# A change to a kernel

A Trainium2 kernel in raw Bass. Each change is traced through the code before it is run; then its result is given, and at the end why.

## The inputs

The reference program's inputs, by name, type and shape:

~~~text
x: float32 [64, 256, 256]
adj: int32 [64, 256, 256]
L0_gnn_W1: float32 [256, 256]
L0_gnn_a1: float32 [512, 1]
L0_gnn_W2: float32 [256, 256]
L0_gnn_a2: float32 [512, 1]
L0_gnn_w_ff1: float32 [256, 1024]
L0_gnn_b_ff1: float32 [1024]
L0_gnn_w_ff2: float32 [1024, 256]
L0_gnn_b_ff2: float32 [256]
L0_gnn_g_ln1: float32 [256]
L0_gnn_b_ln1: float32 [256]
L0_gnn_g_ln2: float32 [256]
L0_gnn_b_ln2: float32 [256]
L1_gnn_Wq: float32 [256, 256]
L1_gnn_bq: float32 [256]
L1_gnn_Wk: float32 [256, 256]
L1_gnn_bk: float32 [256]
L1_gnn_Wv: float32 [4, 256, 256]
L1_gnn_bv: float32 [4, 256]
L1_gnn_Wo: float32 [256, 256]
L1_gnn_bo: float32 [256]
L1_gnn_W1: float32 [256, 1024]
L1_gnn_b1: float32 [1024]
L1_gnn_W2: float32 [1024, 256]
L1_gnn_b2: float32 [256]
L1_gnn_g1: float32 [256]
L1_gnn_beta1: float32 [256]
L1_gnn_g2: float32 [256]
L1_gnn_beta2: float32 [256]
~~~

## The kernel

This version passes the check below. Parts that the changes do not touch are left out, as marked.

~~~python
import concourse.bass as bass
from concourse import mybir
from contextlib import ExitStack
class Event:
    def __init__(self, sem, per_graph):
        self.sem, self.per_graph = sem, per_graph
    def __call__(self, g, n):
        return self.sem, g * self.per_graph + n
def adj_seq_kernel(nc: bass.Bass, x, xT, adjT, p0, p1, out):
    f32, f32r, i32 = mybir.dt.float32, mybir.dt.float32r, mybir.dt.int32
    ALU, ACT, AX = mybir.AluOpType, mybir.ActivationFunctionType, mybir.AxisListType
    B, N, D = x.shape
    P = 128
    C = D // P
    assert N == D == C * P
    U = p0["w_ff1"].shape[1]
    UC = U // P
    R = p1["Wv"].shape[0]
    RA = 2
    XR = R - RA + 1
    H = 8
    DH = D // H
    HG = P // DH
    SCALE = 1.0 / float(DH) ** 0.5
    ALPHA, NEG, EPS = 0.2, -9000000000000000.0, 1e-5
    WE = D + 2
    ctx = ExitStack()
    with ctx:
        def sb(name, shape, dt=f32, c=ctx):
            return c.enter_context(nc.sbuf_tensor(name, shape, dt))
        def pair(name, shape, c=ctx):
            return sb(name + "_hi", shape, f32r, c), sb(name + "_lo", shape, f32r, c)
        def staged_pair(name, full_name, shape):
            hi, first = sb(name + "_hi", shape, f32r), ExitStack()
            full = sb(full_name, shape, f32, first)
            first.close()
            return (hi, sb(name + "_lo", shape, f32r)), full
        def ps(name, shape):
            return ctx.enter_context(nc.psum_tensor(name, shape, f32))
        def event(name, per_graph):
            return Event(ctx.enter_context(nc.semaphore(name)), per_graph)
        def value(t):
            return (t if isinstance(t, bass.AP) else t[:]).bitcast(f32)
        gat_w = [pair(f"gat_w{l}", [P, C, WE]) for l in range(2)]
        up_w = [pair(f"up_w{l}", [P, C, U]) for l in range(2)]
        down_w = [pair(f"down_w{l}", [P, UC, D]) for l in range(2)]
        q_w, k_w, o_w = pair("q_w", [P, C, D]), pair("k_w", [P, C, D]), sb("o_w", [P, C, D])
        v_w = pair("v_w", [P, C, R * D])
# ... lines 49 to 52 left out
        shift_col = [sb(f"shift_col{n}", [P, C]) for n in range(3)]
        up_bias = [sb(f"up_bias{l}", [P, UC]) for l in range(2)]
        qk_bias = sb("qk_bias", [P, 2, C])
        ident = sb("ident", [P, P])
# ... lines 57 to 61 left out
        raw_up = [sb(f"raw_up{l}", [P, C, U], c=raw_ctx) for l in range(2)]
        raw_down = [sb(f"raw_down{l}", [P, UC, D], c=raw_ctx) for l in range(2)]
        raw_qk = [sb(f"raw_{n}", [P, C, D], c=raw_ctx) for n in "qk"]
        raw_v = sb("raw_v", [P, C, R * D], c=raw_ctx)
        raw_next = [sb(f"raw_next{n}", [P, D], c=raw_ctx) for n in range(3)]
        raw_ctx.close()
        prob = [sb(f"prob{hg}", [P, HG, C, N]) for hg in range(2)]
        masked = sb("masked", [P, 2, HG, C * N])
        hid, hid_full = staged_pair("hid", "hid_full", [P, UC, N])
        v_sb = sb("v_sb", [P, C, R * D])
        ao, rec_rows, rec_wide = sb("ao", [P, C, N]), sb("rec_rows", [P, C, N]), sb("rec_wide", [P, 2, C, P])
# ... lines 73 to 91 left out
        more_flag = sb("more_flag", [1, 1], i32)
        s_least = sb("s_least", [P, 2 * HG * C])
        s_sum, s_rec = sb("s_sum", [P, 2 * HG * C]), sb("s_rec", [P, 2 * HG * C])
        ps_g = ps("ps_g", [P, 2, 512])
        ps_f = ps("ps_f", [P, 1, 512])
        ps_ao = ps("ps_ao", [P, 1, 512])
        ps1 = ps("ps1", [P, 4, 512])
        prep_a = event("prep_a", 0)
        prep_v = event("prep_v", 0)
# ... lines 101 to 117 left out
        h1_hi, h1_lo = event("h1_hi", 1), event("h1_lo", 1)
        ysum = [event(f"ysum{n}", 1) for n in range(4)]
        stat_set = [event(f"stat_set{n}", 2) for n in range(4)]
        mv_set = [event(f"mv_set{n}", 2) for n in range(4)]
# ... lines 122 to 127 left out
        hT_lo = [event(f"hT_lo{n}", 1) for n in range(3)]
        up_done = [event(f"up_done{l}", UC // 2) for l in range(2)]
        hid_set = [event(f"hid_set{l}", UC) for l in range(2)]
        hid_hi = [event(f"hid_hi{l}", UC // 2) for l in range(2)]
        hid_lo = [event(f"hid_lo{l}", UC // 2) for l in range(2)]
        down_done = [event(f"down_done{l}", 1) for l in range(2)]
        adj_top_set, adj_reaches_set = event("adj_top_set", 1), event("adj_reaches_set", 1)
# ... lines 135 to 140 left out
        s_least_set = event("s_least_set", 4)
        prob_set = event("prob_set", 4 * HG)
        s_rec_set, rec_wide_set = event("s_rec_set", 4), event("rec_wide_set", 2)
        prob_turned = event("prob_turned", 2 * HG)
        probT_set = event("probT_set", 2 * HG)
        masked_set, masked_more_set = event("masked_set", 4), event("masked_more_set", 4 * XR)
        outside_set = event("outside_set", 4)
# ... lines 148 to 151 left out
        def sp_features(sp, g):
            if not isinstance(g, int) or g > 0:
                sp.wait_ge(*wh_done(g - 1, 4))
            sp.dma_start(xT_in[:], xT[g].rearrange("(k p) n -> p k n", p=P)).then_inc(xT_loaded.sem, 16)
        def sp_edges0(sp, g):
            if not isinstance(g, int) or g > 0:
                sp.wait_ge(*g_least_set(g - 1, 4))
            sp.dma_start(adj0_in[:], adjT[g].rearrange("(k p) n -> p k n", p=P)).then_inc(adj0_loaded.sem, 16)
        def sp_nodes(sp, g):
            if not isinstance(g, int) or g > 0:
                sp.wait_ge(*turned[0](g - 1, 1))
                sp.wait_ge(*res_set[0](g - 1, 1))
            sp.dma_start(norm[0][:], x[g].rearrange("(k p) n -> p k n", p=P)).then_inc(x_loaded.sem, 16)
        def sp_edges1(sp, g):
            if not isinstance(g, int) or g > 0:
                sp.wait_ge(*masked_set(g - 1, 4))
                sp.wait_ge(*masked_more_set(g - 1, 4 * XR))
            sp.dma_start(adj1_in[:], adjT[g].rearrange("(k p) n -> p k n", p=P)).then_inc(adj1_loaded.sem, 16)
        def sp_store(sp, g):
            sp.wait_ge(*res_set[3](g, 2))
            sp.dma_start(out[g].rearrange("(k p) n -> p k n", p=P), norm[3][:]).then_inc(stored.sem, 16)
        def sp_body(sp, t, gat, att1, ff1):
            if gat:
                sp_features(sp, t + 3)
                sp_edges0(sp, t + 3)
                sp_nodes(sp, t + 3)
            if att1:
                sp_edges1(sp, t + 1)
            if ff1:
                sp_store(sp, t - 1)
        def product(ps_out, left, right, first, last):
            nc.tensor.matmul(ps_out, left[0], right[0], start=first, stop=False)
            nc.tensor.matmul(ps_out, left[0], right[1], start=False, stop=False)
            return nc.tensor.matmul(ps_out, left[1], right[0], start=False, stop=last)
        more = {}
        def cut(halves, *index):
            return tuple(h[(slice(None), *index)] for h in halves)
        def nodes(c):
            return slice(c * P, (c + 1) * P)
        WH1 = slice(WE, WE + P)
        def pe_gat_rows(pe, g, l):
            if l == 0:
                pe.wait_ge(*x_hi(g, 1))
                pe.wait_ge(*x_lo(g, 1))
                if not isinstance(g, int) or g > 0:
                    pe.wait_ge(*hT_lo[0](g - 1, 1))
            else:
                pe.wait_ge(*h1_hi(g, 1))
                pe.wait_ge(*h1_lo(g, 1))
            for k in range(C):
                last = product(ps_g[:, 0, 0:WE], cut(gT, k, nodes(0)), cut(gat_w[l], k), k == 0, k == C - 1)
            last.then_inc(wh_done.sem, 1)
        def pe_gat_cols(pe, g, l):
            for k in range(C):
                last = product(ps_g[:, 1, 0:WE], cut(gT, k, nodes(1)), cut(gat_w[l], k), k == 0, k == C - 1)
            last.then_inc(wh_done.sem, 1)
        def pe_gat_wh1(pe, g, l):
            pe.wait_ge(*wh12_set(g, l + 1))
            for i in range(C):
                last = nc.tensor.transpose(ps_g[:, i, WH1], wh12[:, i, 1:2].broadcast_to([P, P]), ident[:])
            last.then_inc(wh1_done.sem, 1)
        def pe_gat_mix(pe, g, l):
            pe.wait_ge(*wh_lo(g, l + 1))
            pe.wait_ge(*att_lo(g, 2 * l + 2))
            left, right = (wh, att_s) if l == 0 else (att_s, wh)
            for i in range(C):
                for k in range(C):
                    last = product(ps_g[:, 0, i * 256:(i + 1) * 256], cut(left, k, nodes(i)), cut(right, k),
                                   k == 0, k == C - 1)
            last.then_inc(mix_done.sem, 1)
        turn_bank = [ps_g[:, 1, :], ps_f[:, 0, :], ps_ao[:, 0, :]]
        def pe_turn(pe, g, n):
            pe.wait_ge(*norm_set[n](g, 2))
            for i in range(C):
                for f in range(C):
                    last = nc.tensor.transpose(turn_bank[n][:, f * N + i * P:f * N + (i + 1) * P],
                                               norm[n][:, i, nodes(f)], ident[:])
            last.then_inc(turned[n].sem, 1)
        ff_in = [0, 2]
        def pe_up(pe, g, l, m):
            if m == 0:
                pe.wait_ge(*hT_hi[ff_in[l]](g, 1))
                pe.wait_ge(*hT_lo[ff_in[l]](g, 1))
                if l == 1 and (not isinstance(g, int) or g < B - 2):
                    pe.wait_ge(*hT_lo[1](g + 2, 1))
                elif l == 1 and g > 0:
                    pe.wait_ge(*ysum[3](g - 1, 1))
                if l == 0 and (not isinstance(g, int) or g > 2):
                    pe.wait_ge(*ysum[3](g - 3, 1))
            else:
                pe.wait_ge(*hid_set[l](g, 2 * m))
            for u in range(2):
                for k in range(C):
                    last = product(ps_f[:, 0, u * N:(u + 1) * N], cut(up_w[l], k, nodes(2 * m + u)),
                                   cut(hT[ff_in[l]], k), k == 0, k == C - 1)
            last.then_inc(up_done[l].sem, 1)
        def pe_down(pe, g, l, i, half):
            if i == 0 and half == 0:
                pe.wait_ge(*hid_set[l](g, UC))
            for k in range(half * UC // 2, (half + 1) * UC // 2):
                if i == 0 and k % 2 == 0:
                    pe.wait_ge(*hid_lo[l](g, k // 2 + 1))
                last = product(ps_f[:, 0, i * D:(i + 1) * D], cut(hid, k, nodes(i)), cut(down_w[l], k),
                               k == 0, k == UC - 1)
            if i == C - 1 and half == 1:
                last.then_inc(down_done[l].sem, 1)
        def pe_qk(pe, g):
            pe.wait_ge(*hT_hi[1](g, 1))
            pe.wait_ge(*hT_lo[1](g, 1))
            if not isinstance(g, int) or g > 0:
                pe.wait_ge(*probT_set(g - 1, HG + 2))
            for b, w in enumerate((q_w, k_w)):
                for c in range(C):
                    for k in range(C):
                        last = product(ps1[:, b, c * N:(c + 1) * N], cut(w, k, nodes(c)), cut(hT[1], k),
                                       k == 0, k == C - 1)
                last.then_inc(qk_done.sem, 1)
        V_PARTS = [(0, 0), (1, 0), (0, 1), (1, 1)]
        def v_product(g, n):
            j, rr = V_PARTS[n]
            for k in range(C):
                last = product(ps_ao[:, 0, :], cut(hT[1], k, nodes(j)), cut(v_w, k, slice(rr * 512, rr * 512 + 512)),
                               k == 0, k == C - 1)
            return last
        def pe_reach(pe, g):
            pe.wait_ge(*adj_reaches_set(g, 1))
            if not isinstance(g, int) or g > 0:
                pe.wait_ge(*hT_lo[2](g - 1, 1))
            nc.tensor.matmul(ps_ao[0:1, 0, 0:1], adj_reaches[:], adj_reaches[:], start=True,
                             stop=True).then_inc(reach_counted.sem, 1)
        def pe_v(pe, g, n):
            if n == 0:
                pe.wait_ge(*flag_set(g, 1))
            if n:
                pe.wait_ge(*v_set(g, n))
            v_product(g, n).then_inc(v_done.sem, 1)
        def pe_flag(pe, g):
            pe.wait_ge(*flag_set(g, 1))
            pe.sem_inc(gate_t.sem, 1)
            more["pe"] = pe.value_load(more_flag[0:1, 0:1])
        def pe_v_more(pe, g):
            with pe.If(more["pe"] > 0):
                for n in range(2):
                    pe.wait_ge(*(v_more_set(g, 1) if n else v_set(g, 2)))
                    v_product(g, 2 + n).then_inc(v_more_done.sem, 1)
            with pe.Else():
                pe.sem_inc(v_more_done.sem, 2)
        def pe_scores(pe, g, hg):
            if hg == 0:
                pe.wait_ge(*qk_set(g, 4))
                if not isinstance(g, int) or g > 0:
                    pe.wait_ge(*probT_set(g - 1, 2 * HG))
            else:
                pe.wait_ge(*probT_set(g, HG))
            for i in range(C):
                for h in range(HG):
                    rows = slice(h * DH, (h + 1) * DH)
                    last = nc.tensor.matmul(ps1[:, h, i * N:(i + 1) * N], qk[rows, 0, hg, nodes(i)],
                                            qk[rows, 1, hg, :], start=True, stop=True)
            last.then_inc(s_done.sem, 1)
        def pe_prob_turn(pe, g, hg, m):
            for h in (2 * m, 2 * m + 1):
                if h % 2 == 0:
                    pe.wait_ge(*prob_set(g, C * (hg * HG + h + 2)))
                for i in range(C):
                    for j in range(C):
                        last = nc.tensor.transpose(ps1[:, h, j * N + i * P:j * N + (i + 1) * P],
                                                   prob[hg][:, h, i, nodes(j)], ident[:])
                last.then_inc(prob_turned.sem, 1)
        def av_product(hg, r, weights, first, last):
            for j in range(C):
                for h in range(HG):
                    col = r * D + hg * P + h * DH
                    done = nc.tensor.matmul(ps_ao[h * DH:(h + 1) * DH, 0, hg * N:(hg + 1) * N],
                                            v_sb[:, j, col:col + DH], weights(h, j),
                                            start=(first and j == 0), stop=(last and j == C - 1),
                                            skip_group_check=True)
            return done
        def masked_keys(hg):
            return lambda h, j: masked[:, hg, h, j * N:(j + 1) * N]
        def pe_rec_rows(pe, g, hg):
            pe.wait_ge(*rec_wide_set(g, hg + 1))
            for i in range(C):
                nc.tensor.transpose(ps_ao[:, 0, (1 - hg) * N + i * P:(1 - hg) * N + (i + 1) * P],
                                    rec_wide[:, hg, i, :], ident[:])
        def pe_av_all(pe, g, hg):
            if hg == 0:
                pe.wait_ge(*v_set(g, 2))
                pe.wait_ge(*v_more_set(g, 2))
            else:
                pe.wait_ge(*ao_set(g, 1))
            pe_rec_rows(pe, g, hg)
            pe.wait_ge(*probT_set(g, (hg + 1) * HG))
            av_product(hg, 0, lambda h, j: prob[hg][:, h, j, :], True, False).then_inc(av_done.sem, 1)
        def pe_av_one(pe, g, hg):
            pe.wait_ge(*masked_set(g, 2 * hg + 2))
            av_product(hg, 1, masked_keys(hg), False, True).then_inc(av_done.sem, 1)
        def pe_av_more(pe, g, hg):
            with pe.If(more["pe"] > 0):
                for e in range(XR):
                    pe.wait_ge(*masked_more_set(g, 2 * (hg * XR + e) + 2))
                    av_product(hg, RA + e if e < XR - 1 else 0, masked_keys(hg), False,
                               e == XR - 1).then_inc(av_more_done.sem, 1)
            with pe.Else():
                pe.sem_inc(av_more_done.sem, XR)
        def pe_wo(pe, g):
            pe.wait_ge(*ao_set(g, 2))
            for i in range(C):
                for k in range(C):
                    last = nc.tensor.matmul(ps_ao[:, 0, i * D:(i + 1) * D], ao[:, k, nodes(i)], o_w[:, k, :],
                                            start=(k == 0), stop=(k == C - 1))
            last.then_inc(wo_done.sem, 1)
        def pe_body(pe, t, gat, ff0, att1, ff1):
            a, b, c, d = t + 1, t, t + 2, t - 1
            if att1:
                pe_qk(pe, b)
            if ff0:
                pe_up(pe, a, 0, 0)
            if att1:
                pe_scores(pe, b, 0)
            if ff0:
                pe_up(pe, a, 0, 1)
            if gat:
                pe_gat_rows(pe, c, 0)
            if ff1:
                pe_wo(pe, d)
            if ff0:
                pe_up(pe, a, 0, 2)
            if gat:
                pe_gat_cols(pe, c, 0)
                pe_gat_wh1(pe, c, 0)
            if att1:
                pe_prob_turn(pe, b, 0, 0)
            if ff0:
                pe_up(pe, a, 0, 3)
            if att1:
                pe_prob_turn(pe, b, 0, 1)
                pe_scores(pe, b, 1)
            if ff0:
                pe_down(pe, a, 0, 0, 0)
            if ff0:
                pe_down(pe, a, 0, 0, 1)
            if ff1:
                pe_turn(pe, d, 2)
            if gat:
                pe_gat_mix(pe, c, 0)
            if ff0:
                pe_down(pe, a, 0, 1, 0)
                pe_down(pe, a, 0, 1, 1)
            if att1:
                pe_reach(pe, b)
            if gat:
                pe_gat_rows(pe, c, 1)
                pe_gat_cols(pe, c, 1)
                if isinstance(t, int) and t == -2:
                    pe_setup(pe)
                pe_gat_wh1(pe, c, 1)
            if att1:
                pe_v(pe, b, 0)
                pe_flag(pe, b)
                pe_prob_turn(pe, b, 1, 0)
                pe_v(pe, b, 1)
                pe_v_more(pe, b)
            if ff0:
                pe_turn(pe, a, 1)
            if att1:
                pe_prob_turn(pe, b, 1, 1)
                pe_av_all(pe, b, 0)
            if ff1:
                pe_up(pe, d, 1, 0)
            if att1:
                pe_av_one(pe, b, 0)
                pe_av_more(pe, b, 0)
            if ff1:
                pe_up(pe, d, 1, 1)
            if gat:
                pe_gat_mix(pe, c, 1)
            if ff1:
                pe_up(pe, d, 1, 2)
            if att1:
                pe_av_all(pe, b, 1)
            if ff1:
                pe_up(pe, d, 1, 3)
            if att1:
                pe_av_one(pe, b, 1)
            if ff1:
                pe_down(pe, d, 1, 0, 0)
            if att1:
                pe_av_more(pe, b, 1)
            if ff1:
                pe_down(pe, d, 1, 0, 1)
                pe_down(pe, d, 1, 1, 0)
            if gat:
                pe_turn(pe, c, 0)
            if ff1:
                pe_down(pe, d, 1, 1, 1)
        def act_gat_pre(act, g, l):
            act.wait_ge(*wh1_done(g, l + 1))
            for j in range(C):
                act.activation(score[:, j, :].rearrange("p (i n) -> p i n", n=P), ps_g[:, :, WH1], ACT.Identity,
                               bias=wh12[:, j, 0:1]).then_inc(pre_set.sem, 1)
        def act_gat_wh(act, g, l):
            act.wait_ge(*wh1_done(g, l + 1))
            act.activation(wh[0][:], ps_g[:, :, 0:D], ACT.Copy).then_inc(wh_hi.sem, 1)
        def act_gat_exp(act, g, l):
            act.wait_ge(*g_least_set(g, 2 * l + 2))
            for j in range(C):
                act.activation(score[:, j, :], score[:, j, :], ACT.Exp, bias=g_least[:, j:j + 1], scale=-1.0,
                               accum_out=g_sum[:, j:j + 1]).then_inc(att_set.sem, 1)
        def act_h1(act, g):
            act.wait_ge(*mix_done(g, 1))
            act.activation(gT[0][:].rearrange("p c n -> p (c n)"), ps_g[:, 0, :], ACT.Copy).then_inc(h1_hi.sem, 1)
        def act_turned(act, g, n):
            act.wait_ge(*turned[n](g, 1))
            act.activation(hT[n][0][:].rearrange("p c n -> p (c n)"), turn_bank[n], ACT.Copy).then_inc(hT_hi[n].sem, 1)
        def act_hidden(act, g, l, m):
            act.wait_ge(*up_done[l](g, m + 1))
            for u in range(2):
                act.activation(hid_full[:, 2 * m + u, :], ps_f[:, 0, u * N:(u + 1) * N],
                               ACT.Relu if l == 0 else ACT.Gelu,
                               bias=up_bias[l][:, 2 * m + u:2 * m + u + 1]).then_inc(hid_set[l].sem, 1)
            act.wait_ge(*hid_set[l](g, 2 * m + 2))
            act.activation(hid[0][:, 2 * m:2 * m + 2, :], hid_full[:, 2 * m:2 * m + 2, :], ACT.Copy).then_inc(hid_hi[l].sem, 1)
        def act_qk(act, g):
            for b in range(2):
                act.wait_ge(*qk_done(g, b + 1))
                for c in range(C):
                    act.activation(qk[:, b, c, :], ps1[:, b, c * N:(c + 1) * N], ACT.Identity,
                                   bias=qk_bias[:, b, c:c + 1]).then_inc(qk_set.sem, 1)
        def act_prob(act, g, hg, m):
            for h in (2 * m, 2 * m + 1):
                if h % 2 == 0:
                    act.wait_ge(*s_least_set(g, 2 * hg + h // 2 + 1))
                for i in range(C):
                    col = (hg * HG + h) * C + i
                    act.activation(prob[hg][:, h, i, :], ps1[:, h, i * N:(i + 1) * N], ACT.Exp,
                                   bias=s_least[:, col:col + 1], scale=-1.0,
                                   accum_out=s_sum[:, col:col + 1]).then_inc(prob_set.sem, 1)
        def act_prob_turned(act, g, hg, m):
            for h in (2 * m, 2 * m + 1):
                act.wait_ge(*prob_turned(g, hg * HG + h + 1))
                act.activation(prob[hg][:, h, :, :].rearrange("p c n -> p (c n)"), ps1[:, h, :],
                               ACT.Copy).then_inc(probT_set.sem, 1)
        def act_ao(act, g, hg):
            act.wait_ge(*av_done(g, 2 * hg + 2))
            act.wait_ge(*av_more_done(g, (hg + 1) * XR))
            act.activation(rec_rows[:, hg, :], ps_ao[:, 0, (1 - hg) * N:(2 - hg) * N],
                           ACT.Copy).then_inc(rec_rows_set.sem, 1)
        def act_body(act, t, gat, ff0, att1, ff1):
            a, b, c, d = t + 1, t, t + 2, t - 1
            if att1:
                act_qk(act, b)
            if ff0:
                act_hidden(act, a, 0, 0)
            if att1:
                act_prob(act, b, 0, 0)
            if ff0:
                act_hidden(act, a, 0, 1)
            if att1:
                act_prob(act, b, 0, 1)
            if ff0:
                act_hidden(act, a, 0, 2)
            if att1:
                act_prob_turned(act, b, 0, 0)
            if gat:
# ... lines 517 to 526 left out
            if gat:
                act_h1(act, c)
                if isinstance(t, int) and t == -2:
                    act_setup(act)
            if ff1:
                act_turned(act, d, 2)
            if att1:
# ... lines 534 to 541 left out
            if ff0:
                act_turned(act, a, 1)
            if ff1:
                act_hidden(act, d, 1, 0)
            if att1:
                act_ao(act, b, 0)
                act_prob_turned(act, b, 1, 1)
            if ff1:
                act_hidden(act, d, 1, 1)
                act_hidden(act, d, 1, 2)
# ... lines 552 to 556 left out
        def dve_gat_in(dve, g):
            dve.wait_ge(*xT_loaded(g, 16))
            dve.tensor_copy(gT[0][:], xT_in[:]).then_inc(x_hi.sem, 1)
        def dve_fence(dve, g):
            dve.wait_ge(*adj0_loaded(g, 16))
            dve.tensor_scalar(fence, adj0_in[:], 0.0, -NEG, ALU.is_le, ALU.mult).then_inc(fence_set.sem, 1)
        def dve_gat_wh12(dve, g, l):
            dve.wait_ge(*wh_done(g, 2 * l + 2))
            dve.tensor_copy(wh12[:], ps_g[:, :, D:WE]).then_inc(wh12_set.sem, 1)
        def dve_gat_wh(dve, g, l):
            dve.wait_ge(*wh_hi(g, l + 1))
            dve.wait_ge(*pre_set(g, 2 * l + 2))
            dve.tensor_tensor(wh[1][:], ps_g[:, :, 0:D], value(wh[0][:]), ALU.subtract).then_inc(wh_lo.sem, 1)
        def dve_gat_score(dve, g, l):
            dve.wait_ge(*pre_set(g, 2 * l + 2))
            dve.scalar_tensor_tensor(out=score[:], in0=score[:], scalar=ALPHA, in1=score[:],
                                     op0=ALU.mult, op1=ALU.min).then_inc(score_set.sem, 1)
            dve.wait_ge(*score_set(g, l + 1))
            if l == 0:
                dve.wait_ge(*fence_set(g, 1))
            dve.sem_inc(gate_v.sem, 1)
            for j in range(C):
                dve.tensor_tensor_reduce(out=score[:, j, :], in0=score[:, j, :], in1=fence[:, j, :], scale=1.0,
                                         scalar=3.0e38, op0=ALU.add, op1=ALU.min,
                                         accum_out=g_least[:, j:j + 1]).then_inc(g_least_set.sem, 1)
        def dve_gat_split(dve, g, l):
            dve.wait_ge(*att_set(g, 2 * l + 2))
            dve.reciprocal(g_rec[:], g_sum[:]).then_inc(g_rec_set.sem, 1)
            dve.wait_ge(*g_rec_set(g, l + 1))
            for j in range(C):
                dve.tensor_scalar(att_s[0][:, j, :], score[:, j, :], g_rec[:, j:j + 1], None,
                                  ALU.mult).then_inc(att_hi.sem, 1)
            dve.wait_ge(*att_hi(g, 2 * l + 2))
            for j in range(C):
                dve.scalar_tensor_tensor(out=att_s[1][:, j, :], in0=score[:, j, :], scalar=g_rec[:, j:j + 1],
                                         in1=value(att_s[0][:, j, :]), op0=ALU.mult,
                                         op1=ALU.subtract).then_inc(att_lo.sem, 1)
        def dve_h1(dve, g):
            dve.wait_ge(*h1_hi(g, 1))
            dve.tensor_tensor(gT[1][:].rearrange("p c n -> p (c n)"), ps_g[:, 0, :],
                              value(gT[0][:]).rearrange("p c n -> p (c n)"), ALU.subtract).then_inc(h1_lo.sem, 1)
        ln_bank = [ps_g[:, 0, :], ps_f[:, 0, :], ps_ao[:, 0, :], ps_f[:, 0, :]]
        ln_done = [lambda g: mix_done(g, 2), lambda g: down_done[0](g, 1), lambda g: wo_done(g, 1),
                   lambda g: down_done[1](g, 1)]
        def dve_norm(dve, g, n):
            dve.wait_ge(*ln_done[n](g))
            dve.wait_ge(*(x_loaded(g, 16) if n == 0 else res_set[n - 1](g, 2)))
            if n == 1 and (not isinstance(g, int) or g > 0):
                dve.wait_ge(*res_set[1](g - 1, 1))
            if n == 3 and (not isinstance(g, int) or g > 0):
                dve.wait_ge(*stored(g - 1, 16))
            residual = norm[0] if n == 0 else res[n - 1]
            y = norm[n]
            dve.tensor_tensor(y[:].rearrange("p c n -> p (c n)"), ln_bank[n],
                              residual[:].rearrange("p c n -> p (c n)"), ALU.add).then_inc(ysum[n].sem, 1)
            dve.wait_ge(*ysum[n](g, 1))
            for i in range(C):
                dve.bn_stats(stats[n][:, i, :], y[:, i, :]).then_inc(stat_set[n].sem, 1)
            dve.wait_ge(*stat_set[n](g, 2))
            dve.sem_inc(gate_v.sem, 1)
            for i in range(C):
                dve.bn_aggr(meanvar[n][:, i, :], stats[n][:, i, :]).then_inc(mv_set[n].sem, 1)
            dve.wait_ge(*mv_set[n](g, 2))
            dve.tensor_scalar(vareps[n][:].unsqueeze(2), meanvar[n][:, :, 1:2], EPS, None, ALU.add).then_inc(ve_set[n].sem, 1)
        def dve_norm_end(dve, g, n):
            dve.wait_ge(*rstd_set[n](g, 1))
            for i in range(C):
                dve.tensor_scalar(norm[n][:, i, :], norm[n][:, i, :], meanvar[n][:, i, 0:1], rstd[n][:, i:i + 1],
                                  ALU.subtract, ALU.mult).then_inc(norm_set[n].sem, 1)
        def dve_turned(dve, g, n):
            dve.wait_ge(*hT_hi[n](g, 1))
            dve.tensor_tensor(hT[n][1][:].rearrange("p c n -> p (c n)"), turn_bank[n],
                              value(hT[n][0][:]).rearrange("p c n -> p (c n)"), ALU.subtract).then_inc(hT_lo[n].sem, 1)
        def dve_adj_top(dve, g):
            dve.wait_ge(*adj1_loaded(g, 16))
            edges = adj1_in[:].rearrange("p c n -> p (c n)")
            dve.scalar_tensor_tensor(out=masked[:, 1, 0, :], in0=edges, scalar=1.0, in1=edges, op0=ALU.subtract,
                                     op1=ALU.mult, accum_out=adj_top[:]).then_inc(adj_top_set.sem, 1)
            dve.wait_ge(*adj_top_set(g, 1))
            dve.tensor_scalar(adj_reaches[:], adj_top[:], 1.0, None, ALU.is_ge).then_inc(adj_reaches_set.sem, 1)
        def dve_reach(dve, g):
            dve.wait_ge(*reach_counted(g, 1))
            dve.tensor_copy(more_flag[:], ps_ao[0:1, 0, 0:1]).then_inc(flag_set.sem, 1)
        def dve_flag(dve, g):
            dve.wait_ge(*flag_set(g, 1))
            dve.sem_inc(gate_v.sem, 1)
            more["dve"] = dve.value_load(more_flag[0:1, 0:1])
        def v_out(n):
            j, rr = V_PARTS[n]
            return nc.vector.tensor_tensor(v_sb[:, j, rr * 512:(rr + 1) * 512], ps_ao[:, 0, :],
                                           v_bias[:, rr * 512:(rr + 1) * 512], ALU.add)
        def dve_v(dve, g, n):
            dve.wait_ge(*v_done(g, n + 1))
            v_out(n).then_inc(v_set.sem, 1)
        def dve_v_more(dve, g):
            with dve.If(more["dve"] > 0):
                for n in range(2):
                    dve.wait_ge(*v_more_done(g, n + 1))
                    v_out(2 + n).then_inc(v_more_set.sem, 1)
            with dve.Else():
                dve.sem_inc(v_more_set.sem, 2)
        def dve_least(dve, g, hg, m):
            cols = slice((hg * HG + 2 * m) * C, (hg * HG + 2 * m + 2) * C)
            dve.wait_ge(*s_done(g, hg + 1))
            dve.tensor_reduce(s_least[:, cols], ps1[:, 2 * m:2 * m + 2, :].rearrange("p b (c n) -> p (b c) n", n=N),
                              AX.X, ALU.min).then_inc(s_least_set.sem, 1)
        def dve_rec(dve, g, hg, m):
            cols = slice((hg * HG + 2 * m) * C, (hg * HG + 2 * m + 2) * C)
            dve.wait_ge(*prob_set(g, C * (hg * HG + 2 * m + 2)))
            dve.reciprocal(s_rec[:, cols], s_sum[:, cols]).then_inc(s_rec_set.sem, 1)
        def mask_pair(hg, edges, scalar, op, m):
            return nc.vector.scalar_tensor_tensor(
                out=masked[:, hg, 2 * m:2 * m + 2, :],
                in0=edges.unsqueeze(1).broadcast_to([P, 2, C * N]), scalar=scalar,
                in1=prob[hg][:, 2 * m:2 * m + 2, :, :].rearrange("p h c n -> p h (c n)"),
                op0=op, op1=ALU.mult)
        def dve_mask(dve, g, hg):
            if hg == 0:
                dve.wait_ge(*adj1_loaded(g, 16))
            for m in range(2):
                dve.wait_ge(*probT_set(g, hg * HG + 2 * m + 2))
                mask_pair(hg, adj1_in[:].rearrange("p c n -> p (c n)"), 1.0, ALU.is_equal, m).then_inc(masked_set.sem, 1)
        def dve_mask_more(dve, g, hg):
            with dve.If(more["dve"] > 0):
                edges, outside = adj1_in[:].rearrange("p c n -> p (c n)"), masked[:, 1 - hg, 0, :]
                dve.tensor_scalar(outside, edges, 0.0, -1.0, ALU.is_lt, ALU.mult).then_inc(outside_set.sem, 1)
                dve.wait_ge(*outside_set(g, 2 * hg + 1))
                dve.scalar_tensor_tensor(out=outside, in0=edges, scalar=float(R - 1), in1=outside,
                                         op0=ALU.is_gt, op1=ALU.subtract).then_inc(outside_set.sem, 1)
                dve.wait_ge(*outside_set(g, 2 * hg + 2))
                for e in range(XR):
                    dve.wait_ge(*(av_more_done(g, hg * XR + e) if e else av_done(g, 2 * hg + 2)))
                    for m in range(2):
                        if e < XR - 1:
                            done = mask_pair(hg, edges, float(RA + e), ALU.is_equal, m)
                        else:
                            done = mask_pair(hg, outside, -1.0, ALU.mult, m)
                        done.then_inc(masked_more_set.sem, 1)
            with dve.Else():
                dve.sem_inc(outside_set.sem, 2)
                dve.sem_inc(masked_more_set.sem, 2 * XR)
        def dve_ao(dve, g, hg):
            dve.wait_ge(*rec_rows_set(g, hg + 1))
            dve.tensor_tensor(ao[:, hg, :], ps_ao[:, 0, hg * N:(hg + 1) * N], rec_rows[:, hg, :],
                              ALU.mult).then_inc(ao_set.sem, 1)
        def dve_body(dve, t, gat, ff0, att1, ff1):
            a, b, c, d = t + 1, t, t + 2, t - 1
            if gat:
                dve_fence(dve, c)
                dve_gat_in(dve, c)
            if att1:
                dve_least(dve, b, 0, 0)
                dve_least(dve, b, 0, 1)
                dve_adj_top(dve, b)
                dve_rec(dve, b, 0, 0)
                dve_rec(dve, b, 0, 1)
            if ff1:
                dve_norm(dve, d, 2)
            if gat:
                dve_gat_wh12(dve, c, 0)
                dve_gat_wh(dve, c, 0)
            if ff1:
                dve_norm_end(dve, d, 2)
            if gat:
                dve_gat_score(dve, c, 0)
            if att1:
                dve_least(dve, b, 1, 0)
            if gat:
                dve_gat_split(dve, c, 0)
            if att1:
                dve_mask(dve, b, 0)
                dve_rec(dve, b, 1, 0)
            if ff1:
                dve_turned(dve, d, 2)
            if gat:
                dve_h1(dve, c)
                if isinstance(t, int) and t == -2:
                    dve_setup(dve)
            if att1:
                dve_least(dve, b, 1, 1)
            if ff0:
                dve_norm(dve, a, 1)
            if att1:
                dve_rec(dve, b, 1, 1)
                dve_reach(dve, b)
            if gat:
                dve_gat_wh12(dve, c, 1)
                dve_gat_wh(dve, c, 1)
            if ff0:
                dve_norm_end(dve, a, 1)
            if att1:
                dve_v(dve, b, 0)
            if gat:
                dve_gat_score(dve, c, 1)
            if att1:
                dve_v(dve, b, 1)
                dve_flag(dve, b)
                dve_v_more(dve, b)
            if gat:
                dve_gat_split(dve, c, 1)
            if ff0:
                dve_turned(dve, a, 1)
            if att1:
                dve_mask_more(dve, b, 0)
                dve_ao(dve, b, 0)
                dve_mask(dve, b, 1)
            if gat:
                dve_norm(dve, c, 0)
            if att1:
                dve_mask_more(dve, b, 1)
            if gat:
                dve_norm_end(dve, c, 0)
            if ff1:
                dve_norm(dve, d, 3)
            if att1:
                dve_ao(dve, b, 1)
            if ff1:
                dve_norm_end(dve, d, 3)
            if gat:
                dve_turned(dve, c, 0)
        def pool_gat_in(pool, g):
            pool.wait_ge(*x_hi(g, 1))
            pool.tensor_tensor(gT[1][:], xT_in[:], value(gT[0][:]), ALU.subtract).then_inc(x_lo.sem, 1)
        def pool_rstd(pool, g, n):
            pool.wait_ge(*ve_set[n](g, 1))
            pool.tensor_tensor(rstd[n][:], vareps[n][:], neg_half[:], ALU.pow).then_inc(rstd_set[n].sem, 1)
        def pool_affine(pool, g, n):
            pool.wait_ge(*norm_set[n](g, 2))
            if n == 2:
                pool.wait_ge(*turned[n](g, 1))
            if n in (0, 1) and (not isinstance(g, int) or g > 0):
                pool.wait_ge(*ysum[n + 1](g - 1, 1))
            pool.tensor_tensor(res[n][:], norm[n][:], gain_row[n][:].unsqueeze(1).broadcast_to([P, C, D]),
                               ALU.mult).then_inc(res_set[n].sem, 1)
            pool.wait_ge(*res_set[n](g, 1))
            pool.tensor_tensor(res[n][:], res[n][:], shift_row[n][:].unsqueeze(1).broadcast_to([P, C, D]),
                               ALU.add).then_inc(res_set[n].sem, 1)
        def pool_hidden(pool, g, l, m):
            pool.wait_ge(*hid_hi[l](g, m + 1))
            pool.tensor_tensor(hid[1][:, 2 * m:2 * m + 2, :], hid_full[:, 2 * m:2 * m + 2, :],
                               value(hid[0][:, 2 * m:2 * m + 2, :]), ALU.subtract).then_inc(hid_lo[l].sem, 1)
        def pool_rec_wide(pool, g, hg):
            pool.wait_ge(*s_rec_set(g, 2 * hg + 2))
            if not isinstance(g, int) or g > 0:
                pool.wait_ge(*rec_rows_set(g - 1, hg + 1))
            pool.sem_inc(gate_p.sem, 1)
            cols = s_rec[:].rearrange("p (a h c) -> p a c h", a=2, h=HG)
            pool.tensor_copy(rec_wide[:, hg, :, :].rearrange("p c (h d) -> p c h d", d=DH),
                             cols[:, hg, :, :].unsqueeze(3).broadcast_to([P, C, HG, DH])).then_inc(rec_wide_set.sem, 1)
        def pool_body(pool, t, gat, ff0, att1, ff1):
            a, b, c, d = t + 1, t, t + 2, t - 1
            if gat:
                pool_gat_in(pool, c)
                if isinstance(t, int) and t == -2:
                    pool_setup(pool)
            if ff0:
                pool_hidden(pool, a, 0, 0)
            if ff1:
                pool_rstd(pool, d, 2)
            if ff0:
# ... lines 817 to 822 left out
            if ff0:
                pool_rstd(pool, a, 1)
            if ff1:
                pool_affine(pool, d, 2)
            if att1:
                pool_rec_wide(pool, b, 1)
            if ff1:
                pool_hidden(pool, d, 1, 0)
                pool_hidden(pool, d, 1, 1)
                pool_hidden(pool, d, 1, 2)
                pool_hidden(pool, d, 1, 3)
            if gat:
                pool_rstd(pool, c, 0)
                pool_affine(pool, c, 0)
            if ff1:
                pool_rstd(pool, d, 3)
                pool_affine(pool, d, 3)
        def rows(w):
            return w.rearrange("(k p) n -> p k n", p=P)
        def across(v):
            return v.unsqueeze(0).broadcast_to([P, v.shape[0]])
        def columns(tile, v):
            return tile, v.rearrange("(c p) -> p c", p=P)
# ... lines 846 to 865 left out
        params_in = [ctx.enter_context(nc.semaphore(f"params_in{n}")) for n in range(len(groups))]
        FIRST = 2
        splits = [[(raw_up[0], up_w[0])], [(raw_down[0], down_w[0])],
                  [(raw_qk[0], q_w), (raw_qk[1], k_w)], [(raw_v, v_w)],
                  [(raw_up[1], up_w[1])], [(raw_down[1], down_w[1])]]
        gain_of = [0, None, 1, 1, 2, None]
        POOL_SPLITS = (1, 5)
        gat_splits = [(raw_gat[l], gat_w[l]) for l in range(2)]
        TURNED_A = 2
        WA = TURNED_A + 8
        HI = WA + len(gat_splits)
        LO = HI + len(gat_splits)
        GAT_READY = LO + 3 + R - 1
        Q_TURNED = GAT_READY + 2
        V_DIFF = Q_TURNED + R - 1
        WIDE = V_DIFF + C
        BIASED = 5
        shift_wide = raw_prod[:, 0, 0, :, 0:P]
        PREP_V = WIDE + BIASED + C * sum(len(g) for n, g in enumerate(splits) if n not in POOL_SPLITS)
        PREP_P = 4 + len(POOL_SPLITS)
        V_GROUP = 3
        ahead = [sum(len(g) * (1 if gain_of[n] is None else C) for n, g in enumerate(splits[:m]))
                 for m in range(len(splits) + 1)]
        PREP_A = ahead[-1]
        def sp_setup(sp):
            for n, (group, there) in enumerate(zip(groups, params_in)):
                for dst, src in group:
                    sp.dma_start(dst, src, allow_slow_non_contiguous=True).then_inc(there, 16)
                if n == 0:
                    sp_features(sp, 0)
                    sp_edges0(sp, 0)
                    sp_nodes(sp, 0)
        def act_setup(act):
            for n, group in enumerate(splits):
# ... lines 900 to 904 left out
                for raw, (hi, _) in group:
                    if gain_of[n] is None:
                        act.activation(hi[:], raw[:], ACT.Copy).then_inc(prep_a.sem, 1)
                    else:
                        for k in range(C):
                            act.activation(hi[:, k, :], raw[:, k, :], ACT.Copy,
                                           scale=gain_col[gain_of[n]][:, k:k + 1]).then_inc(prep_a.sem, 1)
        def pe_setup(pe):
# ... lines 913 to 915 left out
            for l in range(2):
                for u in range(UC):
                    for k in range(C):
                        last = nc.tensor.matmul(ps_f[:, 0, l * UC + u:l * UC + u + 1], raw_up[l][:, k, nodes(u)],
                                                shift_col[ff_in[l]][:, k:k + 1], start=(k == 0), stop=(k == C - 1))
                last.then_inc(prep_t.sem, 1)
            pe.wait_ge(prep_v.sem, WIDE)
            for b in range(2):
                for c in range(C):
                    for k in range(C):
                        col = 2 * UC + b * C + c
                        last = nc.tensor.matmul(ps_f[:, 0, col:col + 1], raw_qk[b][:, k, nodes(c)],
                                                shift_col[1][:, k:k + 1], start=(k == 0), stop=(k == C - 1))
            last.then_inc(prep_t.sem, 1)
            for rr in range(R // 2):
                for k in range(C):
                    last = nc.tensor.matmul(ps1[:, rr, :], shift_wide[:, k, :], raw_v[:, k, rr * 512:(rr + 1) * 512],
                                            start=(k == 0), stop=(k == C - 1))
                last.then_inc(prep_t.sem, 1)
        def split_lo(eng, n, done):
            eng.wait_ge(prep_a.sem, ahead[n + 1])
            for raw, (hi, lo) in splits[n]:
                eng.tensor_tensor(lo[:], raw[:], value(hi), ALU.subtract).then_inc(done.sem, 1)
        def split_lo_scaled(dve, n):
            dve.wait_ge(prep_a.sem, ahead[n + 1])
            for raw, (hi, lo) in splits[n]:
                for k in range(C):
                    dve.scalar_tensor_tensor(out=lo[:, k, :], in0=raw[:, k, :], scalar=gain_col[gain_of[n]][:, k:k + 1],
                                             in1=value(hi[:, k, :]), op0=ALU.mult,
                                             op1=ALU.subtract).then_inc(prep_v.sem, 1)
# ... lines 946 to 969 left out
        def dve_setup(dve):
# ... lines 971 to 979 left out
            for n in range(len(splits)):
                if n not in POOL_SPLITS:
                    split_lo_scaled(dve, n)
            dve.wait_ge(prep_t.sem, BIASED)
            for l in range(2):
                dve.tensor_tensor(up_bias[l][:], up_bias[l][:], ps_f[:, 0, l * UC:(l + 1) * UC],
                                  ALU.add).then_inc(prep_v.sem, 1)
            dve.tensor_tensor(qk_bias[:].rearrange("p b c -> p (b c)"), qk_bias[:].rearrange("p b c -> p (b c)"),
                              ps_f[:, 0, 2 * UC:2 * UC + 2 * C], ALU.add).then_inc(prep_v.sem, 1)
            for rr in range(R // 2):
                dve.tensor_tensor(v_bias[:, rr * 512:(rr + 1) * 512], v_bias[:, rr * 512:(rr + 1) * 512],
                                  ps1[:, rr, :], ALU.add).then_inc(prep_v.sem, 1)
        def pool_gat_setup(pool):
            pool.memset(ident[:], 0.0).then_inc(prep_p.sem, 1)
            pool.memset(neg_half[:], -0.5).then_inc(prep_p.sem, 1)
            pool.wait_ge(prep_p.sem, 2)
            pool.affine_select(out=ident[:], in_=ident[:], compare_op=ALU.not_equal, fill=1.0, base=0,
                               pattern=[[-1, P]], channel_multiplier=1).then_inc(prep_p.sem, 2)
        def pool_setup(pool):
            for n in POOL_SPLITS:
                split_lo(pool, n, prep_p)
        def gat_ready(eng):
            eng.wait_ge(prep_v.sem, GAT_READY)
            eng.wait_ge(prep_p.sem, 4)
            eng.wait_ge(params_in[1], 16 * len(groups[1]))
        def ready(eng):
            eng.wait_ge(prep_a.sem, PREP_A)
            eng.wait_ge(prep_v.sem, PREP_V)
            eng.wait_ge(prep_p.sem, PREP_P)
        def run(eng, body):
            gat_ready(eng)
            body(eng, -2, True, False, False, False)
            ready(eng)
            body(eng, -1, True, True, False, False)
            body(eng, 0, True, True, True, False)
            body(eng, 1, True, True, True, True)
            with eng.Fori(2, B - 2) as t:
                body(eng, t, True, True, True, True)
            body(eng, B - 2, False, True, True, True)
            body(eng, B - 1, False, False, True, True)
            body(eng, B, False, False, False, True)
        def sp_run(sp):
            sp_edges1(sp, 0)
            sp_body(sp, -2, True, False, False)
            sp_body(sp, -1, True, False, False)
            sp_body(sp, 0, True, True, False)
            with sp.Fori(1, B - 3) as t:
                sp_body(sp, t, True, True, True)
            sp_body(sp, B - 3, False, True, True)
            sp_body(sp, B - 2, False, True, True)
            sp_body(sp, B - 1, False, False, True)
            sp_body(sp, B, False, False, True)
        block = ctx.enter_context(nc.Block())
        @block.sync
        def _(sp):
            sp_setup(sp)
            sp_run(sp)
            sp.wait_ge(*stored(B - 1, 16))
        @block.tensor
        def _(pe):
            run(pe, pe_body)
        @block.scalar
        def _(act):
            run(act, act_body)
        @block.vector
        def _(dve):
            dve_gat_setup(dve)
            run(dve, dve_body)
        @block.gpsimd
        def _(pool):
            pool_gat_setup(pool)
            run(pool, pool_body)
_L0 = ["W1", "a1", "W2", "a2", "w_ff1", "b_ff1", "w_ff2", "b_ff2", "g_ln1", "b_ln1", "g_ln2", "b_ln2"]
_L1 = ["Wq", "bq", "Wk", "bk", "Wv", "bv", "Wo", "bo", "W1", "b1", "W2", "b2", "g1", "beta1", "g2", "beta2"]
def kernel(**inputs):
# ... lines 1055 to 1059 left out
    def given(name, a):
        a = np.ascontiguousarray(a)
        arrays[name] = a
        return nc.dram_tensor(name, a.shape, mybir.dt.from_np(a.dtype), kind="ExternalInput").ap()
# ... lines 1064 to 1069 left out
    out = nc.dram_tensor("out_nodes", xs.shape, mybir.dt.float32, kind="ExternalOutput").ap()
# ... lines 1071 to 1074 left out
~~~

## The check

Each version is built for the chip and then run in the instruction-level simulator with its race detector on. The run must end, and the outputs must be finite and agree with the reference within bounds. A version can fail by a data race, a semaphore race, a deadlock, NaN or inf, wrong values, a read of memory that it has not written, or a refusal by the build. The simulator fills memory that was never written with NaN and refuses most reads of bytes that still belong to an earlier tile.

## Change 1, to the kernel above

~~~diff
--- before.py
+++ after.py
@@ -222,32 +222,41 @@
         turn_bank = [ps_g[:, 1, :], ps_f[:, 0, :], ps_ao[:, 0, :]]
         def pe_turn(pe, g, n):
             pe.wait_ge(*norm_set[n](g, 2))
+            if n == 2 and (not isinstance(g, int) or g < B - 2):
+                pe.wait_ge(*hid_set[0](g + 2, UC))
             for i in range(C):
                 for f in range(C):
                     last = nc.tensor.transpose(turn_bank[n][:, f * N + i * P:f * N + (i + 1) * P],
                                                norm[n][:, i, nodes(f)], ident[:])
             last.then_inc(turned[n].sem, 1)
         ff_in = [0, 2]
+        up_bank = [[ps_f[:, 0, :], ps_ao[:, 0, :], ps_f[:, 0, :], ps_ao[:, 0, :]],
+                   [ps1[:, 0, :], ps1[:, 1, :], ps_f[:, 0, :], ps1[:, 0, :]]]
         def pe_up(pe, g, l, m):
             if m == 0:
                 pe.wait_ge(*hT_hi[ff_in[l]](g, 1))
                 pe.wait_ge(*hT_lo[ff_in[l]](g, 1))
-                if l == 1 and (not isinstance(g, int) or g < B - 2):
+            if l == 0 and m == 0 and (not isinstance(g, int) or g > 2):
+                pe.wait_ge(*ysum[3](g - 3, 1))
+            if l == 0 and m == 1 and (not isinstance(g, int) or g > 1):
+                pe.wait_ge(*ysum[2](g - 2, 1))
+            if l == 1 and m == 0 and (not isinstance(g, int) or g < B - 1):
+                pe.wait_ge(*probT_set(g + 1, HG + 2))
+            if l == 1 and m == 2:
+                if not isinstance(g, int) or g < B - 2:
                     pe.wait_ge(*hT_lo[1](g + 2, 1))
-                elif l == 1 and g > 0:
+                elif g > 0:
                     pe.wait_ge(*ysum[3](g - 1, 1))
-                if l == 0 and (not isinstance(g, int) or g > 2):
-                    pe.wait_ge(*ysum[3](g - 3, 1))
-            else:
-                pe.wait_ge(*hid_set[l](g, 2 * m))
+            if l == 0 and m >= 2 or l == 1 and m == 3:
+                pe.wait_ge(*hid_set[l](g, 2 * m - 2 if l == 0 else 2))
             for u in range(2):
                 for k in range(C):
-                    last = product(ps_f[:, 0, u * N:(u + 1) * N], cut(up_w[l], k, nodes(2 * m + u)),
+                    last = product(up_bank[l][m][:, u * N:(u + 1) * N], cut(up_w[l], k, nodes(2 * m + u)),
                                    cut(hT[ff_in[l]], k), k == 0, k == C - 1)
             last.then_inc(up_done[l].sem, 1)
         def pe_down(pe, g, l, i, half):
             if i == 0 and half == 0:
-                pe.wait_ge(*hid_set[l](g, UC))
+                pe.wait_ge(*hid_set[l](g, UC - 2))
             for k in range(half * UC // 2, (half + 1) * UC // 2):
                 if i == 0 and k % 2 == 0:
                     pe.wait_ge(*hid_lo[l](g, k // 2 + 1))
@@ -260,6 +269,8 @@
             pe.wait_ge(*hT_lo[1](g, 1))
             if not isinstance(g, int) or g > 0:
                 pe.wait_ge(*probT_set(g - 1, HG + 2))
+            if not isinstance(g, int) or g > 1:
+                pe.wait_ge(*hid_set[1](g - 2, UC))
             for b, w in enumerate((q_w, k_w)):
                 for c in range(C):
                     for k in range(C):
@@ -277,6 +288,8 @@
             pe.wait_ge(*adj_reaches_set(g, 1))
             if not isinstance(g, int) or g > 0:
                 pe.wait_ge(*hT_lo[2](g - 1, 1))
+            if not isinstance(g, int) or g < B - 1:
+                pe.wait_ge(*hid_set[0](g + 1, UC))
             nc.tensor.matmul(ps_ao[0:1, 0, 0:1], adj_reaches[:], adj_reaches[:], start=True,
                              stop=True).then_inc(reach_counted.sem, 1)
         def pe_v(pe, g, n):
@@ -367,14 +380,14 @@
                 pe_qk(pe, b)
             if ff0:
                 pe_up(pe, a, 0, 0)
+            if ff1:
+                pe_wo(pe, d)
             if att1:
                 pe_scores(pe, b, 0)
             if ff0:
                 pe_up(pe, a, 0, 1)
             if gat:
                 pe_gat_rows(pe, c, 0)
-            if ff1:
-                pe_wo(pe, d)
             if ff0:
                 pe_up(pe, a, 0, 2)
             if gat:
@@ -467,7 +480,7 @@
         def act_hidden(act, g, l, m):
             act.wait_ge(*up_done[l](g, m + 1))
             for u in range(2):
-                act.activation(hid_full[:, 2 * m + u, :], ps_f[:, 0, u * N:(u + 1) * N],
+                act.activation(hid_full[:, 2 * m + u, :], up_bank[l][m][:, u * N:(u + 1) * N],
                                ACT.Relu if l == 0 else ACT.Gelu,
                                bias=up_bias[l][:, 2 * m + u:2 * m + u + 1]).then_inc(hid_set[l].sem, 1)
             act.wait_ge(*hid_set[l](g, 2 * m + 2))
@@ -704,14 +717,14 @@
             if gat:
                 dve_fence(dve, c)
                 dve_gat_in(dve, c)
+            if ff1:
+                dve_norm(dve, d, 2)
             if att1:
                 dve_least(dve, b, 0, 0)
                 dve_least(dve, b, 0, 1)
                 dve_adj_top(dve, b)
                 dve_rec(dve, b, 0, 0)
                 dve_rec(dve, b, 0, 1)
-            if ff1:
-                dve_norm(dve, d, 2)
             if gat:
                 dve_gat_wh12(dve, c, 0)
                 dve_gat_wh(dve, c, 0)
~~~

### Trace

1. The diff, hunk by hunk.
 - `pe_turn`: for n == 2, adds `hid_set[0](g + 2, UC)` ahead of the writes to the `ps_ao` bank.
 - `up_bank`: layer 0 products use ps_f, ps_ao, ps_f, ps_ao. Layer 1 products use ps1 bank 0, ps1 bank 1, ps_f, ps1 bank 0. The waits in `pe_up` are rewritten.
 - `pe_down`: the first wait drops from UC to UC - 2.
 - `pe_qk`: adds `hid_set[1](g - 2, UC)`.
 - `pe_reach`: adds `hid_set[0](g + 1, UC)`.
 - `pe_body`: `pe_wo(d)` moves ahead of `pe_scores(b, 0)`.
 - `act_hidden`: reads `up_bank[l][m]`.
 - `dve_body`: `dve_norm(d, 2)` moves ahead of the `dve_least(b, 0, *)` group.
 Left out in part: act_body, act_setup, dve_gat_setup, dve_setup, pe_setup, pool_body, kernel. Nothing is guessed about them beyond what printed semaphore counts force.

2. Constants. HG = 128/32 = 4 and four m steps of two give UC = 8. `hid_set` counts 8 per graph, two per m. `probT_set` counts 8 per graph, one per head. `up_bank` slices are [128, 512] fp32, one bank, and the two 256-column halves fill it. `act_hidden` runs after `up_bank` is defined.

3. Does `pe_up(a, 0, 1)` overwrite ps_ao while something still needs it? With t = 5: a = 6, d = 4. The last writer is `pe_wo(4)`, read by `dve_norm(4, 2)` through `ln_bank[2]`, which increments `ysum[2]`. The new wait is `ysum[2](g - 2, 1)` = `ysum[2](4, 1)`, exactly that read. At t = 1, a = 2 and the wait is `ysum[2](0)`, which exists. At t = 0, a = 1 and no `pe_wo` has run; ps_ao last held `pe_up(0, 0, 3)`, and PE passed `hid_lo[0](0, 4)` in `pe_down(0)`. That count follows `hid_hi` 4, which follows `hid_set` 8. At t = -1 the bank is used first after `ready`. Ordered throughout.

4. The layer 0 ring: m = 2 writes ps_f and waits `hid_set[0](g, 2)`, so m = 0 has been read. m = 3 writes ps_ao and waits `hid_set[0](g, 4)`, so m = 1 has been read. m = 0 writes ps_f after `ysum[3](g - 3)`, at t = 5 the sum for graph 3, whose down product was the last ps_f use. At t = 1 (a = 2) that wait is skipped; ps_f last held `pe_turn(1, 1)`, and `pe_qk(1)` just before waited `hT_lo[1](1, 1)`. At t = 0 `pe_qk(0)` does the same for graph 0.

5. `pe_down` at `hid_set >= 6`: the last ps_f product is m = 2, counts 5 and 6, in both layers. m = 3 sits in ps_ao or ps1. Data are still guarded, since `hid_lo[l](g, k // 2 + 1)` reaches 4 before k = 6. The weaker number suffices.

6. Next ps_ao writers after m = 3. `pe_turn(d, 2)` waits `hid_set[0](d + 2 = a, 8)`. At t = B - 2, d = B - 3 and a = B - 1, wait present. At t = B - 1, d = B - 2, no graph a exists and the wait is skipped. `pe_reach(b)` waits `hid_set[0](b + 1 = a, 8)`, skipped only for b = B - 1. At t = 0, with no turn, that wait alone covers the bank. Could either wait block forever? `pe_down(a, 0, 0, 1)` comes before both in PE order and already requires `hid_lo` 4, so the count is met by then, wherever the hidden step m = 3 stands in the omitted act lines.

7. Layer 1 in ps1. At iteration t, `pe_up(d, 1, 0)` writes bank 0. Prior data in banks 0 and 1 are the turned probabilities of b, heads 0 and 1 of the second group, copied out by `act_prob_turned(b, 1, 0)` as `probT_set` counts 5 and 6. The new wait is `probT_set(g + 1 = b, 6)`, so banks 0 and 1 are both free. m = 1 takes bank 1 under the same wait. `act_prob_turned(b, 1, 1)` may still read banks 2 and 3, which are other banks. m = 3 reuses bank 0 after `hid_set[1](g, 2)`.

8. Could that wait deadlock? ACT prints `act_hidden(d, 1, 0)`, `act_ao(b, 0)`, `act_prob_turned(b, 1, 1)`. The (1, 0) copy is not among the printed calls. `probT_set` counts 5 and 6 must come from the copies of heads 0 and 1, before the printed (1, 1) call, or `dve_mask(b, 1)`, which reads those heads after waiting for count 6, would race in the kernel before the change. `pe_prob_turn(b, 1, 0)` precedes this product. Whether the (1, 0) call could stand between the printed calls is answered by the print: they are contiguous, so it is earlier. Closed.

9. Who next writes ps1 banks 0 and 1? `pe_qk(b)` waits `hid_set[1](b - 2, 8)`. At t = 2 that is graph 0, produced at t = 1; at t = 1 no layer 1 product has run. At t = B no `pe_qk` precedes `pe_up(B - 1, 1, 0)`. Bank 0 held `pe_up(B - 2, 1, 3)`; its read is implied by `hid_lo[1](B - 2, 4)`, which PE took in `pe_down`. The probability copies were covered by `probT_set(B - 1, 8)` in `pe_av_all(B - 1, 1)`.

10. m = 2 of layer 1 writes ps_f. `pe_turn(a, 1)` used it last, and `hT_lo[1](g + 2)` is graph a at this t. For g = B - 2 and B - 1 the wait is `ysum[3](g - 1)`. m = 0 and 1 no longer touch ps_f, so moving the wait loses nothing there. Did it also guard `hid`? `hid_full` and `hid_lo` share bytes through `staged_pair`. ACT overwrites them only after `up_done`, whose products stand behind all of `pe_down(a, 0, ...)` on PE; the Trainium skill's TensorE page says matmuls complete in program order. Reuse stays ordered.

11. Accumulation flags. `pe_av_all`, `pe_av_one` and `pe_av_more` keep groups open in ps_ao. The products between them are layer 1 m = 0 to 3, in ps1 and ps_f, so no start flag clears the bits of the open groups. The PSUM page's rule that `first_mm` clears the bits of a whole bank on the quadrants the matmul writes is respected: each u half closes before the next starts.

12. The moved `pe_wo(d)` waits `ao_set(d, 2)`, set by `dve_ao` in iteration t - 1, after that function's `rec_rows_set` wait covered the ACT read. The moved `dve_norm(d, 2)` waits `wo_done(d)` and `res_set[1](d, 2)`. PE reaches `pe_wo` past waits met only by iteration t - 1 work or loads, then `pe_scores` releases `dve_least`. `pe_up(a, 0, 1)` needs `ysum[2](d)`, which needs only DVE's fence, input copy and that norm. `res_set[1](d)` follows from iteration t - 1, since `dve_norm(a, 1)` there waited `res_set[1](d, 1)`, and the second increment follows directly on Pool. No cycle forms.

13. Does the earlier norm overwrite norm[2] too soon? `pool_affine(d - 1, 2)` reads it and sets `res_set[2]`; `dve_norm(d - 1, 3)` in iteration t - 1 waited for count 2. The PE transposes were covered by `dve_turned`. `dve_adj_top` writes `masked` still after `dve_least`, so it keeps the `s_done` wait. `meanvar[2]` was last read by `dve_norm_end(d - 1, 2)`, whose `norm_set[2]` increments `pool_affine(d - 1, 2)` waited for before it set the `res_set[2]` that `dve_norm(d - 1, 3)` waited for.

14. Semaphores. Each added wait names a counter with a single incrementing engine, ACT for `hid_set` and `probT_set` and DVE for `ysum`, and none is cleared. Static guards use integers, and register-valued iterations lie in 2 to B - 3, where every index exists.

15. Weighing. No fault found. The riskiest new access is the layer 1 product in ps1 bank 0 beside the attention copies, closed by `pe.wait_ge(*probT_set(g + 1, HG + 2))` and, on reuse, by `pe.wait_ge(*hid_set[1](g - 2, UC))`. The ps_ao reuse is closed by `ysum[2](g - 2, 1)`. The forecast is that the version passes; what remains is the left-out act and pool lines.

Verdict before the run: it passes the check (chance of passing: 90 in 100).

### Result

The version passed the check.

## Why change 1 passed

A near version deadlocked:

~~~text
DeadlockException: Deadlock detected!
simulate(): machine quiescent with 46 timeline(s) still parked — deadlock:
  core 0 I-3209: parked on SemWait { wait: SyncWait { sync_type: semaphore, id: 164, ant_name: Some("up_done0"), wait_mode: sem_ge_imm, wait_value: Some(10), wait_reg: None }, receive_overhead_ns: 8 }
  core 0 I-4095: parked on SemWait { wait: SyncWait { sync_type: semaphore, id: 188, ant_name: Some("prob_set"), wait_mode: sem_ge_imm, wait_value: Some(24), wait_reg: None }, receive_overhead_ns: 7 }
[cut]
~~~

From that version to this one:

~~~diff
--- before.py
+++ after.py
@@ -718,4 +718,6 @@
                 dve_fence(dve, c)
                 dve_gat_in(dve, c)
+            if ff1:
+                dve_norm(dve, d, 2)
             if att1:
                 dve_least(dve, b, 0, 0)
@@ -724,6 +726,4 @@
                 dve_rec(dve, b, 0, 0)
                 dve_rec(dve, b, 0, 1)
-            if ff1:
-                dve_norm(dve, d, 2)
             if gat:
                 dve_gat_wh12(dve, c, 0)
~~~

The change makes `pe_up(a, 0, 1)` write the `ps_ao` bank that `dve_norm(d, 2)` reads, so it waits `ysum[2](g - 2, 1)`. That makes Vector's order decisive, and the line that keeps it right is the `dve_norm(dve, d, 2)` moved ahead of `dve_least` and `dve_rec`.

In the near version it stood after `dve_rec(b, 0, 1)`. The message shows `prob_set` awaited at 24. With 16 counts per graph this is 16 + 8, the wait of `dve_rec(1, 0, 1)`. It also shows `up_done0` at 10; with 4 per graph this is 8 + 2, the wait of `act_hidden(2, 0, 1)`. Both belong to t = 1.

ACT issues `act_prob(b, 0, 1)`, which supplies counts 21 to 24, only after that hidden step. The hidden step needs `pe_up(2, 0, 1)`, which likely sat on `ysum[2](0, 1)`; the printed part does not show PE's wait. That count comes from the norm queued behind `dve_rec`, which closes the cycle.

In this version the norm stands ahead of `dve_rec`; it needs `res_set[1](d, 2)`, which follows from iteration t - 1, and `wo_done(d)`, and `pe_wo` precedes both `pe_scores(b, 0)` and `pe_up(a, 0, 1)`, so nothing it awaits lies behind the hidden step. The rule, an in-order queue stopped at an unmet wait, comes from the code's order and the message.

On a chip. No chip run of this version is shown, and a pass in the simulator leaves that open.

The trace in hindsight. The forecast was right. Step 12 decided it: `pe_up(a, 0, 1)` needs `ysum[2](d)`, which "needs only DVE's fence, input copy and that norm". It did not spell out the cycle through `dve_rec` and `act_hidden` that the old position would close.

Step 11 is false in "The products between them are layer 1 m = 0 to 3": `pe_gat_mix(c, 1)` in ps_g and `pe_down(d, 1, 0, 0)` in ps_f also lie between those calls. While a ps_ao group is open the interleaved work is m = 0, m = 3 and that `pe_down`. None touches ps_ao, so the conclusion stands.

Step 8 rested partly on left-out ACT lines for where `act_prob_turned(b, 1, 0)` stands; the pass settles that doubt for the simulated run.

To carry over. When a PSUM bank is reused and a product gains a wait on another engine's read, walk that engine's queue ahead of the read, and check that no earlier wait there depends, through a third engine, on the product itself.
